# A change to a kernel

A Trainium2 kernel in raw Bass. Each change is traced through the code before it is run; then its result is given, and at the end why.

## The inputs

From the reference program:

~~~python
kernel_name = 'mk_prb_d1_jaxref_r8_68b791'
~~~

The reference program's inputs, by name, type and shape:

~~~text
L0_attn_x: float32 [8, 512, 256]
L0_attn_Wq: float32 [16, 256, 16]
L0_attn_bq: float32 [16, 16]
L0_attn_Wk: float32 [16, 256, 16]
L0_attn_bk: float32 [16, 16]
L0_attn_Wv: float32 [16, 256, 16]
L0_attn_bv: float32 [16, 16]
L0_attn_Wo: float32 [256, 256]
L0_attn_bo: float32 [256]
L0_ffn_gate_weight: float32 [64, 256]
L0_ffn_inv_mapping: int32 [8, 8]
L0_ffn_mask_up_W: float32 [8, 256, 8]
L0_ffn_gate_W: float32 [8, 176, 256]
L0_ffn_gate_qa: float32 [8, 8, 8, 256]
L0_ffn_gate_qb: float32 [8, 8, 176, 8]
L0_ffn_gate_scale: float32 [8, 176]
L0_ffn_up_W: float32 [8, 176, 256]
L0_ffn_up_qa: float32 [8, 8, 8, 256]
L0_ffn_up_qb: float32 [8, 8, 176, 8]
L0_ffn_up_scale: float32 [8, 176]
L0_ffn_down_W: float32 [8, 256, 176]
L0_ffn_down_qa: float32 [8, 8, 8, 176]
L0_ffn_down_qb: float32 [8, 8, 256, 8]
L0_ffn_down_scale: float32 [8, 256]
L0_ffn_sh_gate_W: float32 [352, 256]
L0_ffn_sh_up_W: float32 [352, 256]
L0_ffn_sh_down_W: float32 [256, 352]
~~~

## The kernel

This version passes the check below. Parts that the changes do not touch are left out, as marked.

~~~python
from contextlib import ExitStack
import numpy as np
import concourse.bass as bass
from concourse import mybir
F32 = mybir.dt.float32
F32R = mybir.dt.float32r
BF16 = mybir.dt.bfloat16
I32 = mybir.dt.int32
ALU = mybir.AluOpType
ACT = mybir.ActivationFunctionType
AX = mybir.AxisListType.X
ds = bass.ds
# ... lines 13 to 23 left out
E, F, K, R, TOPK = 64, 8, 8, 8, 6
I = 176
IR = I - P
# ... lines 27 to 29 left out
NEG = -3e38
# ... lines 31 to 75 left out
def project(nc, a, g):
    with ExitStack() as ctx:
        sb = lambda n, s, d: ctx.enter_context(nc.sbuf_tensor(n, s, d))
        psum = lambda n, s, d: ctx.enter_context(nc.psum_tensor(n, s, d))
        sem = lambda n: ctx.enter_context(nc.semaphore(n))
# ... lines 81 to 100 left out
        pw_in, const_in, pw_rounded, pw_split = map(sem, "pw_in const_in pw_rounded pw_split".split())
        qkv_kept = [sem(f"qkv_kept{s}") for s in range(2)]
        stats, aggregated, eps_added, root, rooted, normed = map(sem, "stats aggregated eps_added root rooted normed".split())
        turned, x_rounded, x_rest = map(sem, "x_turned x_rounded x_rest".split())
        groups, evacuated = sem("groups_done"), sem("groups_evacuated")
        logits_turned, logits_kept, v_turned, v_kept = map(sem, "logits_turned logits_kept v_turned v_kept".split())
        rest1, part2, part3 = map(sem, "qk_rest1 qk_part2 qk_part3".split())
# ... lines 108 to 110 left out
        with nc.Block() as block:
# ... lines 112 to 151 left out
            def _(dve):
# ... lines 153 to 155 left out
                def norm(t, i, s):
# ... lines 157 to 167 left out
                    for b in range(BLK):
                        last = nc.vector.tensor_scalar(xin[s][:, b], xin[s][:, b], mv[s][:, b, 0:1], rstd[s][:, b:b + 1],
                                                       ALU.subtract, ALU.mult)
# ... lines 171 to 175 left out
                def split(t, s, j):
                    dve.wait_ge(evacuated, EV_TILE * t + EV_TILE + EV[3 + j])
                    dve.wait_ge(part3, 4 * t + j + 1)
                    nc.vector.tensor_tensor(rest[j], qf[j], qs[s][:, j, 0], ALU.subtract).then_inc(rest1, 1)
                    dve.wait_ge(rest1, 4 * t + j + 5)
                    nc.vector.tensor_copy(qs[s][:, j, 1], rest[j]).then_inc(part2, 1)
                def tile(t, i, s, more):
# ... lines 183 to 191 left out
                    split(t, s, 0)
                    split(t, s, 1)
                    if more:
                        x_low(t + 1, 1 - s)
                    split(t, s, 2)
                    split(t, s, 3)
# ... lines 198 to 320 left out
def route_and_share(nc, a, g):
    with ExitStack() as ctx:
        sb = lambda n, s, d: ctx.enter_context(nc.sbuf_tensor(n, s, d))
        psum = lambda n, s, d: ctx.enter_context(nc.psum_tensor(n, s, d))
        sem = lambda n: ctx.enter_context(nc.semaphore(n))
# ... lines 326 to 346 left out
        exped, exped2, dense_turned, dense_copied, picked, soft_turned, soft_copied, soft_rounded, soft_split = map(
            sem, "sm_exped se_exped dense_turned dense_copied picked soft_turned soft_copied soft_rounded soft_split".split())
# ... lines 349 to 358 left out
        gate_up, gated, product, h_rounded, h_ready, summed, added = map(
            sem, "sh_gate_up sh_gated sh_product sh_rounded sh_ready sh_summed sh_added".split())
# ... lines 361 to 371 left out
        with nc.Block() as block:
# ... lines 373 to 404 left out
            def _(dve):
                bc = lambda v, m: v.unsqueeze(2).broadcast_to([P, v.shape[1], m])
                split = lambda v: v.rearrange("p b (f k) -> p (b f) k", k=K)
# ... lines 408 to 413 left out
                def softmax_b(t):
                    base = N1 * t
                    wait_first(dve, passed, exped, t + 1)
                    nc.vector.tensor_reduce(row[:], work[:], AX, ALU.add).then_inc(first_half, 1)
# ... lines 418 to 420 left out
                    nc.vector.tensor_tensor(scores[:, :, 0:E], work[:], bc(row[:], E), ALU.mult).then_inc(first_half, 1)
# ... lines 422 to 433 left out
                    nc.vector.scalar_tensor_tensor(dense[:], marked[:, :, 0:E], -2.0, scores[:, :, 0:E], ALU.is_equal, ALU.mult).then_inc(first_half, 1)
                def experts_a(t):
# ... lines 436 to 440 left out
                    nc.vector.tensor_reduce(soft[:, :, E:SW], flat[:].rearrange("p b (f k) -> p b f k", k=K), AX, ALU.add)
                    nc.vector.tensor_scalar(work2[:], flat[:], 0.0, -1e9, ALU.is_equal, ALU.mult).then_inc(second_half, 1)
                    dve.wait_ge(second_half, base + 2)
                    nc.vector.tensor_tensor(work2[:], work2[:], flat[:], ALU.add).then_inc(second_half, 1)
                    wait_first(dve, passed, second_half, base + 3)
                    nc.vector.tensor_reduce(f8[:], split(work2[:]), AX, ALU.max).then_inc(second_half, 1)
                    dve.wait_ge(second_half, base + 4)
                    nc.vector.tensor_tensor(split(work2[:]), split(work2[:]), bc(f8[:], K), ALU.subtract).then_inc(second_half, 1)
                def experts_b(t):
                    base = N2 * t
                    wait_first(dve, passed, exped2, t + 1)
                    nc.vector.tensor_reduce(f8[:], split(work2[:]), AX, ALU.add).then_inc(second_half, 1)
# ... lines 453 to 455 left out
                    nc.vector.tensor_tensor(soft[:, :, 0:E].rearrange("p b (f k) -> p b f k", k=K),
                                            work2[:].rearrange("p b (f k) -> p b f k", k=K),
                                            f8[:].rearrange("p (b f) -> p b f", f=F).unsqueeze(3).broadcast_to([P, BLK, F, K]),
                                            ALU.mult).then_inc(second_half, 1)
# ... lines 460 to 462 left out
                def gate(t, s, j):
                    dve.wait_ge(gated, 3 * t + j + 1)
                    slot = slot_of(s, j)
                    nc.vector.tensor_tensor(sg[slot][:], sg[slot][:], gu[slot][1][:], ALU.mult).then_inc(product, 1)
                def loaded(t, s):
                    return 8 * (t + s)
                def add(t, s, count):
# ... lines 470 to 472 left out
                    nc.vector.tensor_tensor(v, out_ps[:], v, ALU.add).then_inc(added, 1)
                def tile(t, s, first):
# ... lines 475 to 478 left out
                    if not first:
                        add(t - 1, 1 - s, loaded(t, s))
# ... lines 481 to 500 left out
                add(B - 1, 1, loaded(B, 0))
                split_soft(B - 1, 1)
            @block.scalar
            def _(act):
                def silu(t, s, j):
                    slot = slot_of(s, j)
                    act.wait_ge(gate_up, 3 * t + j + 1)
                    reached(act, h_ready, 3 * t + j - 1)
                    nc.scalar.activation(sg[slot][:], gu[slot][0][:], ACT.Silu).then_inc(gated, 1)
                def round_h(t, s, j):
                    act.wait_ge(product, 3 * t + j + 1)
                    if j == 2:
                        reached(act, summed, t)
                    nc.scalar.activation(h_hi[j][:], sg[slot_of(s, j)][:], ACT.Copy).then_inc(h_rounded, 1)
# ... lines 515 to 547 left out
            def _(pool):
                def tile(t, s, first):
                    for j in range(3):
                        pool.wait_ge(h_rounded, 3 * t + j + 1)
                        nc.gpsimd.tensor_tensor(h_lo[j][:], sg[slot_of(s, j)][:], h_hi[j][:].bitcast(F32), ALU.subtract).then_inc(h_ready, 1)
                tiles(pool, tile)
            @block.tensor
            def _(pe):
                def gates(t, s, j, first):
# ... lines 557 to 559 left out
                    reached(pe, product, 3 * t + j - 1)
# ... lines 561 to 566 left out
                def down(t, j, first=False):
                    if first:
                        pe.wait_ge(w_split, len(PARTS))
                    pe.wait_ge(h_ready, 3 * t + j + 1)
# ... lines 571 to 573 left out
                        last = three_passes(nc, out_ps[:, m], sh_hi[:, W2(j, m)], sh_lo[:, W2(j, m)],
                                            h_hi[j][:], h_lo[j][:], j == 0, j == 2)
                    if j == 2:
                        last.then_inc(summed, 1)
                def turn(v, rows):
                    for b in range(BLK):
                        last = nc.tensor.transpose(turn_ps[0:rows, b], v[:, b], g["ident"][:])
                    return last
                def turn_dense(t, first):
                    if not first:
                        pe.wait_ge(soft_rounded, t)
                    wait_first(pe, passed, first_half, N1 * t + N1)
                    turn(dense, E).then_inc(dense_turned, 1)
                def turn_soft(t, following):
                    pe.wait_ge(dense_copied, following)
                    wait_first(pe, passed, second_half, N2 * t + N2)
                    turn(soft, SW).then_inc(soft_turned, 1)
                def pick_entries(t):
                    wait_first(pe, passed, dense_copied, t + 1)
                    reached(pe, second_half, N2 * (t - 1) + 1)
                    for b in range(BLK):
                        last = nc.tensor.matmul(flat_ps[:, b], dense_t[:, b], pick[:], start=True, stop=True)
                    last.then_inc(picked, 1)
                def tile(t, s, first):
                    gates(t, s, 0, first)
                    if not first:
                        down(t - 1, 2)
                    gates(t, s, 1, first)
                    down(t, 0, first)
                    gates(t, s, 2, first)
                    turn_dense(t, first)
                    down(t, 1)
                    if not first:
                        turn_soft(t - 1, t + 1)
                    else:
                        pe.wait_ge(prepared, 2)
                    pick_entries(t)
                tiles(pe, tile)
                down(B - 1, 2)
                turn_soft(B - 1, B)
def walk(eng, tile):
    def expert(e, ws, first=False, last=False):
        for t in range(B):
            tile(e, t, ws, first and t == 0, last)
    expert(0, 0, first=True)
    with eng.Fori(0, F // 2 - 1) as i:
        expert(2 * i + 1, 1)
        expert(2 * i + 2, 0)
    expert(F - 1, 1, last=True)
def is_first(e):
    return isinstance(e, int) and e == 0
def fetch_sums(sp, g, sums, signal, b):
    sp.dma_start(sums[:], g["y_heads"][ds(b, 1), :, D].rearrange("o h (k n) -> (o h) k n", n=N_SUMS)).then_inc(signal, 16)
def keep_inverses(sp, g, sums, signal, b):
    sp.dma_start(g["r_scr"][ds(b, 1)].rearrange("o h (k n) -> (o h k) n", n=N_SUMS), sums[:]).then_inc(signal, 16)
def experts(nc, a, g):
    with ExitStack() as ctx:
        sb = lambda n, s, d: ctx.enter_context(nc.sbuf_tensor(n, s, d))
        psum = lambda n, s, d: ctx.enter_context(nc.psum_tensor(n, s, d))
        sem = lambda n: ctx.enter_context(nc.semaphore(n))
        w = [sb(f"expert_w{s}", [P, WALL], F32R) for s in range(2)]
        wrep = [sb(f"soft_rep{s}", [P, TT], F32) for s in range(2)]
        srep = sb("scalar_rep", [P, TT], F32)
        gate_pair, up_pair = sb("gate_pair", [P, TT], F32R), sb("up_pair", [P, TT], F32R)
        gate_cat, up_cat = sb("gate_cat", [P, TT], F32R), sb("up_cat", [P, TT], F32R)
        low = sb("low", [P, TT], F32)
        GATE, UP = slice(0, 64), slice(64, P)
        h = [sb(f"h{c}", [P, TT], F32) for c in range(2)]
        h_hi = [sb(f"eh_hi{c}", [P, TT], F32R) for c in range(2)]
        h_lo = [sb(f"eh_lo{c}", [P, TT], F32R) for c in range(2)]
        low2 = h[1]
        low_ps = psum("low_ps", [P, TT], F32)
        gu_ps = [psum(f"expert_gu{m}", [P, TT], F32) for m in range(3)]
        out_ps = psum("expert_out", [P, TT], F32)
        raw, aux, raw_in, aux_in = g["raw"], g["aux"], g["raw_in"], g["aux_in"]
        piece_scaled, piece_rounded, piece_split = map(sem, "piece_scaled piece_rounded piece_split".split())
        cat_mm, cat_rounded, cat_ready = map(sem, "cat_mm cat_rounded cat_ready".split())
        PER_SLOT = [(NP + 1) // 2, NP // 2]
        wrep_in = [sem(f"wrep_in{s}") for s in range(2)]
        srep_in, next_cat_in, gate_cat_in, up_cat_in = map(sem, "srep_in next_cat_in gate_cat_in up_cat_in".split())
# ... lines 654 to 661 stand in the diff
        LOW, A, CC, BB = range(4)
        S_HI = lambda m: slice(WX + m * P, WX + (m + 1) * P)
        S_LO = lambda m: slice(SL + m * P, SL + (m + 1) * P)
        WDS = lambda c, m: slice(WX + WS + (c * 3 + m) * P, WX + WS + (c * 3 + m + 1) * P)
        lo = lambda sl: slice(sl.start + WE + (P if sl.start >= WX else 0), sl.stop + WE + (P if sl.start >= WX else 0))
        IRP = 64
        HALVES = ((0, slice(0, P)), (1, slice(0, IR)))
        q_st, k_st, qk_in = g["q_st"], g["k_st"], g["qk_in"]
        v_st = sb("v_stack", [P, BLK, HQ * 32], F32)
        mx = sb("row_max", [P, HQ * BLK], F32)
        mrest = sb("row_max_rest", [P, HQ * BLK], F32)
        mparts = sb("row_max_parts", [P, 3, HQ * BLK], BF16)
        m_t = sb("row_max_t", [3 * HQ * BLK, P], BF16)
        prob = sb("prob", [P, HQ, P_W], F32)
        y_out = low
        sums = sb("sums", [P, N_SUMS], F32)
        ma_ps = psum("max_ps", [P, TT], F32)
        s_ps = psum("score_ps", [P, TT], F32)
        y_ps = psum("y_ps", [P, TT], F32)
        sums_in, inverted, r_kept = map(sem, "sums_in sums_inverted r_kept".split())
        v_in, m_in, y_kept, passed = sem("v_in"), sem("m_in"), sem("y_kept"), sem("passed")
        row_scored, maxed, m_part, m_turned, m_copied = map(sem, "row_scored maxed m_part m_turned m_copied".split())
        scored, exped, masked, mixed, y_copied = map(sem, "scored exped masked mixed y_copied".split())
        NLOAD = (len(Q_RUNS) + len(K_RUNS)) * 16
        NBLOCK = HQ * BLK
        NGROUP = 10
        ROWS_AT = ["x0b", "x1a", "x1b", "x2a", "x2b", "L2", "LR", "O1"]
        BLOCK_OF = [0, 1, 4, 5, 2, 3, 6, 7]
        GROUP_AT = [{"L2": 0, "O0": 1, "LR": 2, "O1": 3}, {"x0a": 4, "x0b": 5, "x1b": 6, "x2b": 7, "L2": 8, "O0": 9}]
        last_step = 8 * F - 1
        CAT_PARTS = ((slice(64, 96), slice(SL + P, SL + 3 * P), slice(P, 3 * P)),
                     (slice(96, P), slice(SL, SL + P), slice(0, P)),
                     (slice(0, 64), slice(SL + 3 * P, SL + 4 * P), slice(3 * P, 4 * P)))
        ROUND_AT = [(), (0, 1), (), (), (2, 3), (), (4,), ()]
        m_turned_out = s_ps[0:3 * HQ * BLK, 0:P // 2].bitcast(BF16)
        with nc.Block() as block:
            @block.sync
            def _(sp):
                def load_wrep(n, e, t):
                    s, tok = t % 2, slice(t * TT, (t + 1) * TT)
                    reached(sp, weighted2, n - 1)
                    for half in range(2):
                        sp.dma_start(wrep[s][half * 64:half * 64 + 64], g["sw_scr"][ds(e * K, K), tok].unsqueeze(1).broadcast_to([K, R, TT])).then_inc(wrep_in[s], 16)
                def stack_of(e, t):
                    e, t = e + t // B, t % B
                    return g["cat_scr"][ds(e, 1), :, t * TT:(t + 1) * TT].rearrange("o k t -> (o k) t")
                def load_next_cat(e, t):
                    sp.dma_start(gate_cat[96:96 + 3 * K].bitcast(F32), stack_of(e, t)).then_inc(next_cat_in, 16)
                def load_cats(n, e, t):
                    reached(sp, gu_done, 3 * n)
                    sp.dma_start(up_cat[0:3 * K].bitcast(F32), stack_of(e, t)).then_inc(up_cat_in, 16)
                    wait_first(sp, passed, low_done, n + 1)
                    sp.dma_start(gate_cat[64:64 + 3 * K].bitcast(F32), stack_of(e, t)).then_inc(gate_cat_in, 16)
                def load_srep(n, e, t):
                    reached(sp, scaled, 2 * n)
                    sp.dma_start(srep[:], g["sw_scr"][ds(e + E, 1), t * TT:(t + 1) * TT].to_broadcast([P, TT])).then_inc(srep_in, 16)
                def load_piece(f, p):
                    slot = p % 2
                    reached(sp, piece_split, NP * f + (0, 0, 1, 2, 4)[p])
                    if p == 2:
                        wait_first(sp, passed, cat_mm, f + 1)
                    fetch_piece(sp, a, g, f, p)
                def load_mask(f):
                    reached(sp, piece_scaled, 2 * f)
                    fetch_mask(sp, a, g, f)
                def load_scales(f, p):
                    cols = slice(0, 3 * P) if p == 2 else slice(3 * P, 3 * P + C)
                    if p == 2:
                        sp.wait_ge(cat_mm, f + 1)
                    else:
                        sp.wait_ge(piece_scaled, 2 * f + 1)
                    sp.dma_start(aux[:, 0:cols.stop - cols.start], a["scales"][ds(f, 1), cols].to_broadcast([P, cols.stop - cols.start])).then_inc(aux_in, 16)
                def load_weights(f, t):
                    if t == 0:
                        load_piece(f, 0)
                        load_piece(f, 1)
                        load_mask(f)
                    elif t == 2:
                        load_scales(f, 2)
                        load_piece(f, 2)
# ... lines 742 to 803 left out
            def _(dve):
# ... lines 805 to 812 left out
                def weight(n, e, t):
# ... lines 814 to 816 left out
                    nc.vector.tensor_tensor(low[:], low_ps[:], wrep[s][:], ALU.mult).then_inc(weighted, 1)
                def weight2(n, s, between=None):
                    dve.wait_ge(low2_done, n + 1)
                    nc.vector.tensor_tensor(low2[IRP:P], low_ps[IRP:P], wrep[s][IRP:P], ALU.mult).then_inc(weighted2, 1)
                    if between:
                        between("L2")
                    dve.wait_ge(low2_rounded, n + 1)
                    nc.vector.tensor_tensor(h_lo[1][IRP:P], low2[IRP:P], h_hi[1][IRP:P].bitcast(F32), ALU.subtract).then_inc(low2_ready, 1)
                def add(n, t, c):
                    dve.wait_ge(out_done, 2 * n + c + 1)
                    v = g["y"][:, c, t * TT:(t + 1) * TT]
                    nc.vector.tensor_tensor(v, out_ps[:], v, ALU.add).then_inc(added, 1)
                def finish_cat(f, ws):
                    dve.wait_ge(cat_rounded, f + 1)
                    for rows, dst, src in CAT_PARTS:
                        v = w[ws][rows, dst]
                        last = nc.vector.scalar_tensor_tensor(v, v.bitcast(F32), g["cat_sign"][rows, 0:1], y_ps[rows, src], ALU.mult, ALU.add)
                    last.then_inc(cat_ready, 1)
                def split_second(f, ws):
                    dve.wait_ge(piece_rounded, NP * f + 3)
                    for rows, src, dst in ((GATE, 0, 1), (UP, 2, 3)):
                        last = nc.vector.tensor_tensor(w[ws][rows, SL + dst * P:SL + (dst + 2) * P], raw[0][rows, src * P:(src + 2) * P],
                                                       w[ws][rows, WX + src * P:WX + (src + 2) * P].bitcast(F32), ALU.subtract)
                    last.then_inc(piece_split, 1)
                def scale_third(f):
                    dve.wait_ge(aux_in, 16 * (3 * f + 3))
                    dve.wait_ge(raw_in[0], 16 * (PER_SLOT[0] * f + 3))
                    v = raw[0][64:P, P:3 * P]
                    nc.vector.tensor_tensor(v, v, aux[64:P, 0:C], ALU.mult).then_inc(piece_scaled, 1)
                def maximum(quad, k, bank):
                    x = k - k % 8 + BLOCK_OF[k % 8]
                    wd = (x % BLK + 1) * P
                    wait_first(dve, passed, row_scored, NBLOCK * quad + k + 1)
                    nc.vector.tensor_tensor_reduce(out=bank[:, 0:wd], in0=bank[:, 0:wd], in1=g["causal_bf"][:, TT - wd:TT],
                                                   scale=1.0, scalar=NEG, op0=ALU.add, op1=ALU.max,
                                                   accum_out=mx[:, x:x + 1]).then_inc(maxed, 1)
                def split_max(quad):
                    dve.wait_ge(maxed, NBLOCK * quad + NBLOCK)
                    reached(dve, m_turned, quad)
                    nc.vector.tensor_scalar(mparts[:, 0], mx[:], -1.0, None, ALU.mult).then_inc(m_part, 1)
                    dve.wait_ge(m_part, 4 * quad + 1)
                    nc.vector.scalar_tensor_tensor(mrest[:], mx[:], -1.0, mparts[:, 0], ALU.mult, ALU.subtract).then_inc(m_part, 1)
                    dve.wait_ge(m_part, 4 * quad + 2)
                    nc.vector.tensor_copy(mparts[:, 1], mrest[:]).then_inc(m_part, 1)
                    dve.wait_ge(m_part, 4 * quad + 3)
                    nc.vector.tensor_tensor(mparts[:, 2], mrest[:], mparts[:, 1], ALU.subtract).then_inc(m_part, 1)
                def copy_y(quad, n):
                    dve.wait_ge(mixed, quad + 1)
                    dve.wait_ge(low_ready, 2 * n + 2)
                    reached(dve, y_kept, 16 * quad)
                    nc.vector.tensor_copy(y_out[:], y_ps[:]).then_inc(y_copied, 1)
                def step(e, t, ws, first, last):
                    n, q = 8 * e + t, t // 2
                    quad = 4 * e + q
                    before = (t - 1) % B
                    ahead = not (last and q == NQ - 1)
                    def attend(at):
                        if ahead:
                            maximum(quad + 1, 8 * (t % 2) + ROWS_AT.index(at), ma_ps)
                    if first:
                        weight(0, 0, 0)
                    attend("x0b")
                    attend("x1a")
                    if t % 2 == 0:
                        dve.wait_ge(m_turned, quad + 1)
                        reached(dve, m_in, 16 * quad)
                        nc.vector.tensor_copy(m_t[:], m_turned_out).then_inc(m_copied, 1)
                    attend("x1b")
                    attend("x2a")
                    if t == 5 and not last:
                        split_second(e + 1, 1 - ws)
                    if t == 6 and not last:
                        scale_third(e + 1)
                    if t % 2 == 0 and not first:
                        copy_y(quad - 1, n)
                    attend("x2b")
                    if t == 3 and not is_first(e):
                        dve.wait_ge(sums_in, 16 * e)
                        nc.vector.reciprocal(sums[:], sums[:]).then_inc(inverted, 1)
                    if first:
                        attend("L2")
                    else:
# ... lines 899 to 907 stand in the diff
                        reached(dve, y_kept, 16 * quad)
                        weight(n + 1, e + (t + 1) // B, (t + 1) % B)
                    attend("LR")
                    if not first:
                        add(n - 1, before, 1)
                    attend("O1")
                    if t == 1 and not last:
                        finish_cat(e + 1, 1 - ws)
                    if t % 2 == 1 and ahead:
                        split_max(quad + 1)
                for k in range(NBLOCK):
                    maximum(0, k, (ma_ps, s_ps)[k % 2])
                    if k == 3:
                        finish_cat(0, 0)
                split_second(0, 0)
                scale_third(0)
                split_max(0)
                walk(dve, step)
                weight2(last_step, 1)
                add(last_step, B - 1, 0)
                add(last_step, B - 1, 1)
                copy_y(NQUAD - 1, last_step)
            @block.scalar
            def _(act):
                def round_h(n, c, rows):
                    act.wait_ge(scaled, 2 * n + c + 1)
                    reached(act, out_done, 2 * n)
                    nc.scalar.activation(h_hi[c][rows], h[c][rows], ACT.Copy).then_inc(h_rounded, 1)
                def round_piece(f, ws, p):
                    if p in (2, 4):
                        act.wait_ge(piece_scaled, 2 * f + p // 2)
                    else:
                        act.wait_ge(raw_in[p % 2], 16 * (PER_SLOT[p % 2] * f + p // 2 + 1))
                    cols = PIECES[p]
                    nc.scalar.activation(w[ws][:, cols], raw[p % 2][:, 0:cols.stop - cols.start], ACT.Copy).then_inc(piece_rounded, 1)
                def round_cat(f, ws):
                    act.wait_ge(cat_mm, f + 1)
                    for rows, dst, src in CAT_PARTS:
                        last = nc.scalar.activation(w[ws][rows, dst], y_ps[rows, src], ACT.Copy)
                    last.then_inc(cat_rounded, 1)
                def round_low(n):
                    act.wait_ge(weighted, n + 1)
                    for pair, hi in ((gate_pair, GATE), (up_pair, UP)):
                        nc.scalar.activation(pair[hi], low[hi], ACT.Copy).then_inc(low_rounded, 1)
                def copy_low(n):
                    for i, (copy, pair, hi) in enumerate(((gate_cat, gate_pair, GATE), (up_cat, up_pair, UP))):
                        act.wait_ge(low_rounded, 2 * n + i + 1)
                        nc.scalar.activation(copy[hi], pair[hi].bitcast(F32), ACT.Copy).then_inc(low_copied, 1)
                def round_low2(n):
                    act.wait_ge(weighted2, n + 1)
                    nc.scalar.activation(h_hi[1][IRP:P], low2[IRP:P], ACT.Copy).then_inc(low2_rounded, 1)
                def step(e, t, ws, first, last):
                    n, q = 8 * e + t, t // 2
                    quad = 4 * e + q
                    def attend(at):
                        if at not in GROUP_AT[t % 2]:
                            return
                        group = GROUP_AT[t % 2][at]
                        pair, j = group // 5, group % 5
                        if group == 0:
                            reached(act, mixed, quad)
                        act.wait_ge(scored, NGROUP * quad + group + 1)
                        if j < 4:
                            o = prob[:, 2 * pair + j // 2, (j % 2) * TT:(j % 2 + 1) * TT]
                            nc.scalar.activation(o, s_ps[:], ACT.Exp, scale=SCALE).then_inc(exped, 1)
                        else:
                            o = prob[:, 2 * pair:2 * pair + 2, 1024:P_W]
                            nc.scalar.activation(o, s_ps[:].rearrange("p (h t) -> p h t", h=2), ACT.Exp, scale=SCALE).then_inc(exped, 1)
                    if first:
                        round_low(0)
                        copy_low(0)
                    attend("x0a")
                    if not first:
                        round_h(n - 1, *HALVES[0])
                    attend("x0b")
                    if not first:
                        round_h(n - 1, *HALVES[1])
                    attend("x1b")
                    attend("x2b")
                    attend("L2")
                    if not first:
# ... lines 989 to 998 stand in the diff
                        round_low(n + 1)
                    attend("O1")
                    if not (last and t == B - 1):
                        copy_low(n + 1)
                    if not last:
                        if t == 1:
                            reached(act, out_done, 2 * 8 * e)
                            round_cat(e + 1, 1 - ws)
                        for p in ROUND_AT[t]:
                            round_piece(e + 1, 1 - ws, p)
                round_piece(0, 0, 0)
                round_piece(0, 0, 1)
                round_cat(0, 0)
                for p in range(2, NP):
                    round_piece(0, 0, p)
                walk(act, step)
                for half in HALVES:
                    round_h(last_step, *half)
                round_low2(last_step)
            @block.gpsimd
            def _(pool):
                def rest_low(n):
                    for i, (pair, hi, rest) in enumerate(((gate_pair, GATE, UP), (up_pair, UP, GATE))):
                        if i == 0:
                            reached(pool, scaled, 2 * n)
                        else:
                            pool.wait_ge(low_ready, 2 * n + 1)
                        pool.wait_ge(low_rounded, 2 * n + i + 1)
                        nc.gpsimd.tensor_tensor(pair[rest], low[hi], pair[hi].bitcast(F32), ALU.subtract).then_inc(low_ready, 1)
                    pool.wait_ge(low_ready, 2 * n + 2)
                def rest_h(n):
                    for c, rows in HALVES:
                        pool.wait_ge(h_rounded, 2 * n + c + 1)
                        nc.gpsimd.tensor_tensor(h_lo[c][rows], h[c][rows], h_hi[c][rows].bitcast(F32), ALU.subtract).then_inc(h_ready, 1)
                def scale_second(f):
                    pool.wait_ge(aux_in, 16 * (3 * f + 2))
                    pool.wait_ge(raw_in[0], 16 * (PER_SLOT[0] * f + 2))
                    nc.gpsimd.tensor_tensor(raw[0][:, 0:3 * P], raw[0][:, 0:3 * P], aux[:], ALU.mult)
                    nc.gpsimd.tensor_tensor(raw[0][:, 3 * P:WS], raw[0][:, 3 * P:WS], aux[:, P:2 * P], ALU.mult).then_inc(piece_scaled, 1)
                def split_piece(f, ws, p):
                    cols = PIECES[p]
                    pool.wait_ge(piece_rounded, NP * f + p + 1)
                    nc.gpsimd.tensor_tensor(w[ws][:, lo(cols)], raw[p % 2][:, 0:cols.stop - cols.start],
                                            w[ws][:, cols].bitcast(F32), ALU.subtract).then_inc(piece_split, 1)
                def mask(quad, pair):
                    wait_first(pool, passed, exped, NGROUP * quad + 5 * pair + 5)
                    for i in range(BLK):
                        v = prob[:, 2 * pair:2 * pair + 2, P_OFF[i]:P_OFF[i] + P]
                        nc.gpsimd.affine_select(out=v, in_=v, compare_op=ALU.is_ge, fill=0.0, base=0,
                                                pattern=[[0, 2], [1, P]], channel_multiplier=-1).then_inc(masked, 1)
                def step(e, t, ws, first, last):
                    n = 8 * e + t
                    if first:
                        rest_low(0)
                    else:
                        rest_h(n - 1)
                    if t % 2 == 1:
                        mask(4 * e + t // 2, 0)
                    for c, rows in HALVES:
                        pool.wait_ge(product, 2 * n + c + 1)
                        if c == 0:
                            pool.wait_ge(srep_in, 16 * n + 16)
                        nc.gpsimd.tensor_tensor(h[c][rows], h[c][rows], srep[rows], ALU.mult).then_inc(scaled, 1)
                    if not (last and t == B - 1):
                        rest_low(n + 1)
                    if t % 2 == 1:
                        mask(4 * e + t // 2, 1)
                    if not last:
                        if t == 3:
                            scale_second(e + 1)
                        for p in ROUND_AT[t]:
                            if p != 2:
                                split_piece(e + 1, 1 - ws, p)
                for p in range(NP):
                    if p == 2:
                        scale_second(0)
                    else:
                        split_piece(0, 0, p)
                walk(pool, step)
                rest_h(last_step)
            @block.tensor
            def _(pe):
# ... lines 1081 to 1092 left out
                def from_low(n, ws):
                    def add(m, weights, x, stop=False, rows=P):
                        return nc.tensor.matmul(gu_ps[m][:], w[ws][0:rows, weights], x[0:rows], start=False, stop=stop)
                    pe.wait_ge(low_ready, 2 * n + 2)
                    pe.wait_ge(low_copied, 2 * n + 2)
                    add(0, S_HI(0), gate_pair)
                    pe.wait_ge(gate_cat_in, 16 * n + 16)
                    add(0, S_LO(1), gate_cat, True, 96).then_inc(gu_done, 1)
                    add(2, S_LO(2), gate_cat, False, 96)
                    pe.wait_ge(up_cat_in, 16 * n + 16)
                    add(1, S_LO(3), up_cat)
                    add(1, S_HI(2), up_pair, True).then_inc(gu_done, 1)
                    add(2, S_HI(1), gate_pair)
                    add(2, S_HI(3), up_pair)
                    add(2, S_LO(4), up_cat, True).then_inc(gu_done, 1)
                def low_rank2(n, ws, weights_out):
                    pe.wait_ge(h_ready, 2 * n + 2)
# ... lines 1110 to 1153 left out
                def step(e, t, ws, first, last):
# ... lines 1155 to 1177 left out
                    for m in range(3):
                        reached(pe, *((gated, 2 * n - 1), (product, 2 * n - 1), (product, 2 * n))[m])
                        from_x(gu_ps[m][:], (A, BB, CC)[m], t, ws, attend, f"x{m}")
# ... lines 1181 to 1212 left out
def project_out(nc, a, g):
    with ExitStack() as ctx:
        sb = lambda n, s, d: ctx.enter_context(nc.sbuf_tensor(n, s, d))
        psum = lambda n, s, d: ctx.enter_context(nc.psum_tensor(n, s, d))
        sem = lambda n: ctx.enter_context(nc.semaphore(n))
# ... lines 1218 to 1226 left out
        wo_in, sums_in, r_kept, inverted = map(sem, "wo_in last_sums_in last_r_kept last_inverted".split())
        y_in = [sem(f"y_in{s}") for s in range(2)]
        normed, yn_rounded, yn_ready, projected, added, stored = map(
            sem, "y_normed yn_rounded yn_ready projected o_added o_stored".split())
        WO = lambda c, m: slice(c * C + m * P, c * C + (m + 1) * P)
        with nc.Block() as block:
# ... lines 1233 to 1256 left out
            def _(dve):
                def norm(t):
                    s = t % 2
                    dve.wait_ge(y_in[s], 64 * (t // 2 + 1))
                    nc.vector.tensor_tensor(yp[s][:], yp[s][:], rden[s][:], ALU.mult).then_inc(normed, 1)
# ... lines 1262 to 1265 left out
                def add(t):
                    s = t % 2
                    dve.wait_ge(projected, t + 1)
                    for c in range(KC):
                        v = g["y"][:, c, t * TT:(t + 1) * TT]
                        nc.vector.scalar_tensor_tensor(v, out_ps[s][:, c], g["bias"][:, GW + c:GW + c + 1], v, ALU.add, ALU.add).then_inc(added, 1)
# ... lines 1272 to 1275 left out
                for t in range(B):
                    norm(t)
                    rest(t)
                    if t >= 1:
                        add(t - 1)
                add(B - 1)
# ... lines 1282 to 1321 left out
        sem = lambda n: ctx.enter_context(nc.semaphore(n))
# ... lines 1323 to 1335 left out
def lay_out(inputs):
# ... lines 1337 to 1364 left out
    for f in range(F):
# ... lines 1366 to 1369 left out
        ws = np.concatenate([qb[0][:, :P], third(qb[0][:, P:], z(64, IR)), qb[1][:, :P], third(z(64, IR), qb[1][:, P:])], 1)
# ... lines 1371 to 1373 left out
        wd = np.concatenate([inner, z(64 - IR, 3 * P), np.concatenate([z(64, P), qb[2]], 1)], 0)
# ... lines 1375 to 1400 left out
~~~

## The check

Each version is built for the chip and then run in the instruction-level simulator with its race detector on. The run must end, and the outputs must be finite and agree with the reference within bounds. A version can fail by a data race, a semaphore race, a deadlock, NaN or inf, wrong values, a read of memory that it has not written, or a refusal by the build. The simulator fills memory that was never written with NaN and refuses most reads of bytes that still belong to an earlier tile.

## Change 1, to the kernel above

~~~diff
--- before.py
+++ after.py
@@ -654,8 +654,8 @@
         zeroed = sem("zeroed")
         low_done, weighted, low_rounded, low_copied, low_ready = map(
             sem, "low_done weighted low_rounded low_copied low_ready".split())
-        gu_done, gated, product, scaled, h_rounded, h_ready = map(
-            sem, "gu_done gated product scaled h_rounded h_ready".split())
+        gu_done, gated, opened, product, scaled, h_rounded, h_ready = map(
+            sem, "gu_done gated opened product scaled h_rounded h_ready".split())
         low2_done, weighted2, low2_rounded, low2_ready = map(sem, "low2_done weighted2 low2_rounded low2_ready".split())
         out_done, added = sem("expert_out_done"), sem("expert_added")
         WXS = lambda c, m: slice((c * 4 + m) * P, (c * 4 + m + 1) * P)
@@ -899,9 +899,13 @@
                         weight2(n - 1, 1 - t % 2, attend)
                     dve.wait_ge(gated, 2 * n + 1)
                     dve.wait_ge(gu_done, 3 * n + 2)
-                    nc.vector.tensor_tensor(h[0][:], h[0][:], gu_ps[1][:], ALU.mult).then_inc(product, 1)
+                    nc.vector.scalar_tensor_tensor(h[0][:], h[0][:], 1.0, gu_ps[0][:], ALU.add, ALU.mult).then_inc(opened, 1)
+                    dve.wait_ge(opened, 2 * n + 1)
+                    nc.vector.scalar_tensor_tensor(h[0][:], h[0][:], 0.5, gu_ps[1][:], ALU.mult, ALU.mult).then_inc(product, 1)
                     dve.wait_ge(gated, 2 * n + 2)
-                    nc.vector.tensor_tensor(h[1][0:IR], h[1][64:64 + IR], gu_ps[2][64:64 + IR], ALU.mult).then_inc(product, 1)
+                    nc.vector.scalar_tensor_tensor(h[1][64:64 + IR], h[1][0:IR], 1.0, gu_ps[2][0:IR], ALU.add, ALU.mult).then_inc(opened, 1)
+                    dve.wait_ge(opened, 2 * n + 2)
+                    nc.vector.scalar_tensor_tensor(h[1][0:IR], h[1][64:64 + IR], 0.5, gu_ps[2][64:64 + IR], ALU.mult, ALU.mult).then_inc(product, 1)
                     if not first:
                         add(n - 1, before, 0)
                     if not (last and t == B - 1):
@@ -989,10 +993,10 @@
                         round_low2(n - 1)
                     act.wait_ge(gu_done, 3 * n + 1)
                     reached(act, h_ready, 2 * n)
-                    nc.scalar.activation(h[0][:], gu_ps[0][:], ACT.Silu).then_inc(gated, 1)
+                    nc.scalar.activation(h[0][:], gu_ps[0][:], ACT.Tanh, scale=0.5).then_inc(gated, 1)
                     act.wait_ge(gu_done, 3 * n + 3)
                     reached(act, low2_ready, n)
-                    nc.scalar.activation(h[1][64:64 + IR], gu_ps[2][0:IR], ACT.Silu).then_inc(gated, 1)
+                    nc.scalar.activation(h[1][0:IR], gu_ps[2][0:IR], ACT.Tanh, scale=0.5).then_inc(gated, 1)
                     attend("O0")
                     attend("LR")
                     if not (last and t == B - 1):
~~~

### Trace

1. Hunks in order.
- Hunk 1: allocates one new semaphore, `opened`, in `experts`.
- Hunk 2 (vector queue): each of the two `product` multiplies becomes two `scalar_tensor_tensor` instructions with a wait on `opened` between them. New reads are `gu_ps[0]` (all rows), `gu_ps[2][0:IR]` and `h[1][0:IR]`. The new write is `h[1][64:64+IR]`.
- Hunk 3 (scalar queue): Silu becomes Tanh with `scale=0.5`. The second output moves from `h[1][64:64+IR]` to `h[1][0:IR]`.

2. Arithmetic. With g the gate and u the up projection, ACT gives tanh(g/2), since the Trainium skill on ScalarE says ACTIVATE computes `func(scale * in + bias)`. The first vector instruction gives (tanh(g/2)+1)·g and the second multiplies by 0.5 and by u. As 0.5·(1+tanh(g/2)) is sigmoid(g), the result is silu(g)·u. The operand order (in0, scalar, in1, op0, op1) matches `scalar_tensor_tensor(mrest[:], mx[:], -1.0, mparts[:, 0], ALU.mult, ALU.subtract)`. For strongly negative g the sum 1+tanh loses relative accuracy, but the absolute error stays near 1e-7 times |g|. The values agree for both halves, because `gu_ps[2][0:IR]` is the gate part that the old Silu read and rows 64 up are the up part.

3. `opened` counts. Step n=0: the first open gives 1, wait is 2·0+1 = 1. The second gives 2, wait is 2. At n=9: before the step 18, waits 19 and 20. At n=63: 126 before, waits 127 and 128. One engine increments and the same engine waits, one increment per wait, so no other increment can meet a wait. Neither wait is ahead of its own increment in the queue, so neither can hang.

4. Read after write on the vector queue. The second instruction reads `h[0]`, written just before it; `dve.wait_ge(opened, 2 * n + 1)` stands between. The same holds for `h[1][64:112]` with `2 * n + 2`. Both pairs are closed by a completion semaphore.

5. Operand legality. IR = 176-128 = 48. The first half-step reads `h[1]` rows 0:48 and PSUM rows 0:48, and writes rows 64:112. The second reads rows 64:112 of both and writes rows 0:48. Each has one SBUF tensor and one PSUM tensor, so the two-PSUM-input case and the pair of SBUF inputs in different quadrants do not arise. Starts are 0 and 64, outputs are fp32 in SBUF. ACT reads and writes rows 0:48. Nothing here is illegal.

6. ACT's new target `h[1][0:48]`. Previous users are step n-1's Tanh (ACT), open and product (vector), scale (pool), `round_h` (ACT) and `rest_h` (pool). Before the first Tanh stands `reached(act, h_ready, 2 * n)`. For n=1 that is 2: both `rest_h(0)` subtractions are complete, and they follow `scaled`, `product` and `h_rounded`. The new target is free. The old product of step n-1 was itself behind that chain.

7. Vector's new write `h[1][64:112]`, which aliases `low2[64:112]`. In step n, `weight2(n - 1, ...)` writes it, `round_low2(n-1)` on ACT reads it, then the vector subtract reads it. The open waits `gated` 2n+2, and ACT issued that Tanh after `reached(act, low2_ready, n)`, hence after all three. The next overwrite is `weight2(n)` in step n+1. It waits `low2_done` n+1, and the second-stage low matmul of step n needs `h_ready` 2n+2, which follows `product` 2n+2. Vector's own read of rows 64:112 is finished.

8. Does every read of h meet written data? `h[1][0:48]` is written by Tanh before the open, counted by `gated` 2n+2. Rows 64:112 are written by the open before the product reads them. Rows 112:128 are written only by `weight2`, as before. No unwritten bytes enter.

9. `gu_ps[2]`. Vector now reads rows 0:48 of it. PE finished it at `gu_done` 3n+3, waited by ACT before `gated` 2n+2. ACT's own read completed at that same increment, so the two readers do not share the bank at once. PE rewrites it in step n+1 behind `(product, 2 * n)` with n replaced by n+1, i.e. 2n+2, which follows both vector reads. Closed.

10. `gu_ps[0]`, the serious place. Formerly ACT alone read it, and PE's rewrite waits `(gated, 2 * n - 1)`. In step 1 that is `gated` 1, which is met before vector's open of step 0 has read the bank. Taken alone, this wait does not cover the new read: PE write against vector read in one bank would be a race and a PSUM collision. Does anything else hold PE?

11. Vector's queue in step 0 runs: weight(0), row maxima and the copy into `m_t` up to `attend("L2")`, open, product, open, product, weight(1), `attend("LR")`, `attend("O1")`. Every maximum in the walk uses the one bank `ma_ps` and writes it in place. The PE row for O1 must therefore wait for the LR row's `maxed`, or the passing kernel would already race on `ma_ps`. That LR maximum stands behind the open, whose completion was waited through `opened` 1. So PE, in scoring the O1 row of step 0, has already been ordered after the read of `gu_ps[0]`, provided that row is scored before step 1's `from_x`. The PE body is in omitted lines 1155 to 1177 and 1181 to 1212; the wait itself is not printed, though the labels and `row_scored` numbering place this row at O1.

12. Middle trip, n=9. The same row chain holds, and there is a second one: `out_ps` is one bank for both halves. PE's second output half of step 8, in step 9, must wait for `add(8, ..., 0)`, which stands after both products of step 9 on the vector queue. `added` thus implies `opened` 19. PE reaches step 10's `from_x(gu_ps[0])` afterwards.

13. Last trips, n=62 and 63. `ahead` is false there, so the row chain is gone, but the output chain remains: `add(61, ..., 0)` in step 62 follows step 62's open, and PE's second output half of step 61 waits for it before the x0 matmuls of step 63. After step 63 no `gu_ps[0]` rewrite appears in the printed epilogues. Inside a step, PE's last write to `gu_ps[0]` is the matmul with `gu_done` 3n+1, and vector waits 3n+2 before reading.

14. `h[0]`. ACT writes it, vector opens it in place after `gated` 2n+1, multiplies after `opened`, pool scales after `product`. ACT's next write is behind `h_ready`. No new reader is outside the chain.

15. Cycles. The open adds no wait on another engine beyond those already standing: `gated` 2n+1 and `gu_done` 3n+2 precede it, `gated` 2n+2 precedes the second. ACT needs neither `product` nor `opened` of step n for its second Tanh. No new edge closes a loop.

16. Weighing. The riskiest access is vector's read of `gu_ps[0]`, whose nominal guard on PE is now too weak by itself. It is covered transitively by `maxed` for the LR row and by `added` for the first output half, both ordered after `opened` by `dve.wait_ge(opened, 2 * n + 1)`. What remains is that the PE waits are unprinted. The other places close, mostly on printed lines, so the forecast is a pass, with a data race on `gu_ps[0]` as the alternative.

Verdict before the run: it passes the check (chance of passing: 81 in 100).

### Result

The version passed the check.

## Why change 1 passed

A near version read memory that it had not written, or went out of bounds:

~~~text
RuntimeError: Attempt to read data for sbuf tensor h1 (id: 82) accessed memory that's potentially conflicting with
  - h_hi1 (line 323, 
~~~

From that version to this one:

~~~diff
--- before.py
+++ after.py
@@ -904,7 +904,7 @@
                     nc.vector.scalar_tensor_tensor(h[0][:], h[0][:], 0.5, gu_ps[1][:], ALU.mult, ALU.mult).then_inc(product, 1)
                     dve.wait_ge(gated, 2 * n + 2)
-                    nc.vector.scalar_tensor_tensor(h[1][0:IR], h[1][0:IR], 1.0, gu_ps[2][0:IR], ALU.add, ALU.mult).then_inc(opened, 1)
+                    nc.vector.scalar_tensor_tensor(h[1][64:64 + IR], h[1][0:IR], 1.0, gu_ps[2][0:IR], ALU.add, ALU.mult).then_inc(opened, 1)
                     dve.wait_ge(opened, 2 * n + 2)
-                    nc.vector.scalar_tensor_tensor(h[1][0:IR], h[1][0:IR], 0.5, gu_ps[2][64:64 + IR], ALU.mult, ALU.mult).then_inc(product, 1)
+                    nc.vector.scalar_tensor_tensor(h[1][0:IR], h[1][64:64 + IR], 0.5, gu_ps[2][64:64 + IR], ALU.mult, ALU.mult).then_inc(product, 1)
                     if not first:
                         add(n - 1, before, 0)
@@ -997,5 +997,5 @@
                     act.wait_ge(gu_done, 3 * n + 3)
                     reached(act, low2_ready, n)
-                    nc.scalar.activation(h[1][64:64 + IR], gu_ps[2][0:IR], ACT.Tanh, scale=0.5).then_inc(gated, 1)
+                    nc.scalar.activation(h[1][0:IR], gu_ps[2][0:IR], ACT.Tanh, scale=0.5).then_inc(gated, 1)
                     attend("O0")
                     attend("LR")
~~~

The easiest place to break is the second half. The opening instruction reads `h[1][0:IR]`, rows 0:48, which nothing else printed in `experts` has written under that name before the open at step 0. What keeps it right is `nc.scalar.activation(h[1][0:IR], gu_ps[2][0:IR], ACT.Tanh, scale=0.5).then_inc(gated, 1)`, which the vector queue waits for with `dve.wait_ge(gated, 2 * n + 2)`.

In the near version that activation wrote `h[1][64:64 + IR]`, rows 64:112, while the opening read stayed at `h[1][0:IR]`. The first trip therefore read bytes of `h1` whose owner was still an earlier tensor. The message names `h1` and `h_hi1` at line 323, the `sb` helper of `route_and_share`. The reading instruction is not named; the first open is likely. The rule comes from the check's text: most reads of bytes still belonging to an earlier tile are refused.

In this version the open writes rows 64:112, and the product reads them after `dve.wait_ge(opened, 2 * n + 2)`. Those rows alias `low2`; `reached(act, low2_ready, n)` before the Tanh keeps its previous use complete.

The widened read of `gu_ps[0]` outruns the guard `(gated, 2 * n - 1)`. It passed, likely through later vector work that PE awaits; the PE waits on `maxed` and `added` are not printed.

The trace in hindsight. Step 8 decided it: Tanh writes `h[1][0:48]` before the open, and the open writes rows 64:112 before the product. The near version breaks exactly the first of these. Steps 6 and 7 correctly close reuse of both row ranges.



Steps 11 to 13 rest on left-out PE waits: that `maxed` for the LR row precedes the O1 row, and that `added` precedes the second output half. Step 11 says so for the first and step 16 for both; steps 12 and 13 state the `added` wait as a fact. The pass settles that the simulator found no race on `gu_ps[0]`, though not which wait ordered it, and nothing about the chip.

To carry over. When an activation's output, or a read of it, moves to other partitions of a tensor, check on the first trip that each following read names rows already written under that name. When a second engine starts reading a PSUM bank, check that some wait which the writer passes before it rewrites the bank covers that new read, directly or through a later completion.
